# A change to a kernel

A Trainium2 kernel in raw Bass. Each change is traced through the code before it is run; then its result is given, and at the end why.

## The inputs

From the reference program:

~~~python
kernel_name = 'mk_macaron_d1_jaxref_r8_663ae5'
_drawn_inputs = setup_inputs
def setup_inputs(seed: int=0):
    np.random.seed(seed)
    _w = jnp.asarray
    def _L0_attn_setup():
        import jax, jax.numpy as jnp
        import numpy as np
        import math
        DIM_EMB = 128
        DIM_QK = 128
        DIM_V = 128
        NORM_FACT = 1.0 / math.sqrt(DIM_EMB)
        key = jax.random.key(seed)
        k0, k1, k2, k3 = jax.random.split(key, 4)
        x = jax.random.normal(k0, (4, 512, DIM_EMB), dtype=jnp.float32)
        s = 1.0 / math.sqrt(DIM_EMB)
        Wq = jax.random.uniform(k1, (DIM_QK, DIM_EMB), jnp.float32, -s, s)
        Wk = jax.random.uniform(k2, (DIM_QK, DIM_EMB), jnp.float32, -s, s)
        Wv = jax.random.uniform(k3, (DIM_V, DIM_EMB), jnp.float32, -s, s)
        return {'x': x, 'Wq': Wq, 'Wk': Wk, 'Wv': Wv}
    _L0_attn_in = _L0_attn_setup()
    def _L0_ffn_setup():
        import jax, jax.numpy as jnp
        import numpy as np
        TOP_K = 8
        key = jax.random.key(seed)
        ks = jax.random.split(key, 6)
        B, S, D, F, E = (2, 128, 128, 64, 64)
        x = jax.random.normal(ks[0], (B, S, D), dtype=jnp.float32)
        centroids = jax.random.normal(ks[1], (E, D), dtype=jnp.float32) * 0.05
        expert_biases = jnp.zeros((E,), dtype=jnp.float32)
        Ws_up = jax.random.normal(ks[2], (D, F), dtype=jnp.float32) / np.sqrt(D)
        Ws_down = jax.random.normal(ks[3], (F, D), dtype=jnp.float32) / np.sqrt(F)
        W_up = jax.random.normal(ks[4], (E, D, F), dtype=jnp.float32) / np.sqrt(D)
        W_down = jax.random.normal(ks[5], (E, F, D), dtype=jnp.float32) / np.sqrt(F)
        return {'x': x, 'centroids': centroids, 'expert_biases': expert_biases, 'Ws_up': Ws_up, 'Ws_down': Ws_down, 'W_up': W_up, 'W_down': W_down}
    _L0_ffn_in = _L0_ffn_setup()
    _d = {'L0_attn_x': _L0_attn_in['x'], 'L0_attn_Wq': _L0_attn_in['Wq'], 'L0_attn_Wk': _L0_attn_in['Wk'], 'L0_attn_Wv': _L0_attn_in['Wv'], 'L0_ffn_centroids': _L0_ffn_in['centroids'], 'L0_ffn_expert_biases': _L0_ffn_in['expert_biases'], 'L0_ffn_Ws_up': _L0_ffn_in['Ws_up'], 'L0_ffn_Ws_down': _L0_ffn_in['Ws_down'], 'L0_ffn_W_up': _L0_ffn_in['W_up'], 'L0_ffn_W_down': _L0_ffn_in['W_down']}
    _x0 = _d['L0_attn_x']
    _d['L0_attn_x'] = jax.random.normal(jax.random.fold_in(jax.random.key(seed), 1), (1, 2048, 128), dtype=_x0.dtype)
    del _x0
    return _d
def setup_inputs(seed=0):
    import zlib
    import numpy as np
    out = dict(_drawn_inputs(seed))
    spreads = {'L0_ffn_expert_biases': (0.0, 0.1)}
    factors = {}
    for name, (base, spread) in spreads.items():
        noise = np.random.default_rng([zlib.crc32(name.encode()), seed]).standard_normal(out[name].shape)
        drawn = base * np.exp(spread * noise) if base else spread * noise
        out[name] = jnp.asarray(drawn.astype(out[name].dtype))
    for name, factor in factors.items():
        out[name] = (out[name] * factor).astype(out[name].dtype)
    return out
~~~

## The kernel

This version passes the check below. Parts that the changes do not touch are left out, as marked.

~~~python
import itertools
from contextlib import ExitStack
import concourse.bass as bass
from concourse import mybir
F32 = mybir.dt.float32
F32R = mybir.dt.float32r
ALU = mybir.AluOpType
ACT = mybir.ActivationFunctionType
AX = mybir.AxisListType.X
P = 128
CH = 512
TPC = CH // P
EPS = 1e-5
TOP = 8
LAG = 4
NG, NGP = 3, 5
NH = 4
NB = 6
EARLY = 6
STORE = 30
GT = 2
PRE = 3
FIRST = 12
LEADS = (4, 2)
WARM = 5
T_XT, T_AFF = 12, 13
SHARE = (0, 0, 1, 7)
LOWEST = -3.4e38
TINY = 1e-15
def macaron_kernel(nc, x_d, wup_d, wdn_d, wsup_d, wsdn_d, cent_d, bias_d, wq_d, wk_d, wv_d, gates_d, out_d):
    T, D = x_d.shape
    E = cent_d.shape[1]
    F = wsup_d.shape[1]
    assert D == P and 2 * F == P and 2 * E == P and T % CH == 0
    NT = T // P
    NCH = T // CH
    PAIRS = E // 2
    UNITS = PAIRS + 1
    NQ = NT // GT
    GW = GT * P
    KB = T // CH
    NORM = 1.0 / float(D) ** 0.5
    NR = 14
    WP = 8
    PW = E * F // WP
    x_v = x_d.rearrange("(c p t) d -> p c t d", p=P, t=TPC)
    out_v = out_d.rearrange("(c p t) d -> p c t d", p=P, t=TPC)
    with ExitStack() as ctx:
        def sb(name, shape, dt=F32, stack=ctx):
            return stack.enter_context(nc.sbuf_tensor(name, shape, dt))
        def sem(name):
            return ctx.enter_context(nc.semaphore(name))
# ... lines 53 to 70 left out
        SM = E + F + 2 * D
# ... lines 72 to 80 left out
        LOADED = E + F + D
# ... lines 82 to 85 left out
        rec = sb("rec", [P, TPC, E])
# ... lines 87 to 97 left out
        biased_a, aff_a = sb("biased_a", [P, TPC, E], F32, ffn), sb("aff_a", [P, TPC, E], F32, ffn)
# ... lines 99 to 104 left out
        xnT, xn = [xnT_a, xnT_b], [xn_a, xn_b]
        biased, aff = [biased_a, biased_b], [aff_a, aff_b]
        pT = [sb("pT_hi", [P, 2, NT, GW], F32R), sb("pT_lo", [P, 2, NT, GW], F32R)]
        prow = sb("prow", [P, T])
# ... lines 109 to 113 left out
        bank = [ctx.enter_context(nc.psum_tensor(f"bank{i}", [P, CH], F32)) for i in range(4)]
        lrow = ctx.enter_context(nc.psum_tensor("lrow", [P, 4 * CH], F32))
        hid = [lrow[:, i * CH:(i + 1) * CH] for i in range(NH)]
        gate = [bank[3][:, :], bank[1][:, :]]
        yacc = [bank[0], bank[1]]
        mp, mq = bank[2], bank[3]
        tb, ob = [bank[2], bank[3]], [bank[0], bank[1]]
        s_x = [sem(f"x_in{c}") for c in range(NCH)]
        s_x0b = sem("x_in0_second_half")
        s_small, s_value, s_qk, s_bias = sem("small_in"), sem("value_in"), sem("qk_in"), sem("bias_in")
        s_eps, s_zero = sem("eps_made"), sem("cw_zeroed")
        j_out, j_aff, j_silu, j_hi, j_lo = (sem("shared_" + n) for n in ("and_aff", "aff_copied", "silu", "hi", "lo"))
        s_pad = sem("wsdn_pad_zeroed")
        f_xT, f_hi, f_lo, f_bias = (sem("first_" + n) for n in ("xT", "hi", "lo", "biased"))
        s_raw = [sem(f"raw_in{i}") for i in range(NR)]
        s_out = sem("out_stored")
        s_pool = sem("pool_step")
        s_id, s_spread = sem("ident_made"), sem("spread_made")
        s_wh, s_wl = sem("small_hi_made"), sem("small_lo_made")
        s_whi = sem("weight_piece_hi")
        s_w = sem("weight_piece_split")
        s_sel = sem("sel_piece_made")
        s_gates, s_gout = sem("gates_copied"), sem("gates_stored")
        s_wide = [sem(f"gates_spread{i}") for i in range(NB)]
        s_hid, s_gate = sem("hidden_ready"), sem("gate_ready")
# ... lines 139 to 141 left out
        s_dve = sem("dve_step")
        p_st, p_rs, p_xn, p_xT, p_hi, p_lo = (sem("p_" + n) for n in ("stats", "rstd", "xn", "xT", "hi", "lo"))
        p_aff, p_affs, p_bias, p_max, p_sil, p_top, p_w, p_inv, p_cw, p_cwT, p_cwr = (
            sem("p_" + n) for n in ("aff", "aff_read", "biased", "max", "sil", "top", "w", "inv", "cw", "cwT", "cwT_read"))
        z_y, z_yT, z_x = (sem("z_" + n) for n in ("y", "yT", "x"))
        e_y, e_yT, e_x, e_st, e_rs, e_xn, e_xT, e_hi, e_lo = (
# ... lines 148 to 155 left out
        def chunk(parts, c):
            return [a[:, c * CH:(c + 1) * CH] for a in parts]
        def proj_bank(c):
            return bank[0][:, :] if c == NCH - 1 else mq[:, :]
        def values(c, h):
            return v[h][:, c * TPC:(c + 1) * TPC, :]
        def early_unit(u, n):
            return n % NCH == 0 and 1 <= u <= EARLY
        def nth_gated(u, n):
            return n * PAIRS + u
        def nth_spread(u, n):
            return n // NCH * EARLY + u - 1
        def landed(u, n):
            slot, last = (nth_gated(u, n) - 1) % NB, nth_gated(u, n) - 1
            return sum(not early_unit(w % PAIRS + 1, w // PAIRS) for w in range(slot, last + 1, NB))
        def slot_of(u, n):
            return (nth_gated(u, n) - 1) % NB
        def place(u, n):
            return n * PAIRS + u + n // NCH
        def unit_at(U):
            f, at = divmod(U, NCH * PAIRS + 1)
            return ((at - 1) % PAIRS + 1, f * NCH + (at - 1) // PAIRS) if at else (0, f * NCH)
        def before(u, n):
            return unit_at(place(u, n) - 1)
        def joint(n):
            return n - n // NCH
        def on_pool(U):
            u, n = unit_at(U)
            return u % 3 != 0 and (u < UNITS - 1 or n % NCH < NCH - 1) and (n > 0 or u > EARLY)
        def lows(U, pool):
            return sum(on_pool(w) == pool for w in range(U + 1))
        def wait_low(eng, U):
            pool = on_pool(U)
            eng.wait_ge(s_glop if pool else s_glo, lows(U, pool))
        def flat(t):
            return t[:, :, :].rearrange("p t d -> p (t d)")
        def gated_at(U):
            if on_pool(U):
                return gated[:, (lows(U, True) - 1) % NG, :]
            return hid[U % NH]
        def low_part(eng, U):
            m = P if unit_at(U)[0] else F
            eng.wait_ge(s_ghi, U + 1)
            return eng.tensor_tensor(gpart[1][0:m, U % NGP, :], gated_at(U)[0:m, :],
                                     gpart[0][0:m, U % NGP, :].bitcast(F32), ALU.subtract)
        def wait_hid_free(eng, U):
            if on_pool(U):
                eng.wait_ge(s_gated, nth_gated(*unit_at(U)))
            else:
                wait_low(eng, U)
        def piece(k, part):
            w = (wup[part], flat(wdn[part]))[k % 2]
            return w[:, (k // 2) * PW:(k // 2 + 1) * PW]
        block = ctx.enter_context(nc.Block())
        @block.sync
        def _(sp):
            def load_x(c):
                sp.dma_start(x[:, c * TPC:(c + 1) * TPC, :], x_v[:, c, :, :]).then_inc(s_x[c], 16)
# ... lines 214 to 217 left out
            def load_piece(k):
                if k >= NR:
                    sp.wait_ge(s_w, k - NR + 1)
                src = (wup_d, wdn_d)[k % 2][:, (k // 2) * PW:(k // 2 + 1) * PW]
                sp.dma_start(raw[:, k % NR, :], src).then_inc(s_raw[k % NR], 16)
# ... lines 223 to 226 left out
            def store_gates(n):
                sp.wait_ge(s_gates, n + 1)
                sp.dma_start(gates_d[n], gates[:, :]).then_inc(s_gout, 16)
            for n in range(2 * NCH):
# ... lines 231 to 256 left out
        def _(pool):
            steps = [0]
            def link(ins):
                steps[0] += 1
                ins.then_inc(s_pool, 1)
                pool.wait_ge(s_pool, steps[0])
            def rstd(k, n, stats, done):
                pool.wait_ge(stats, n + 1)
                ve, y = (rs[:, k, i, :] for i in range(2))
                link(nc.gpsimd.tensor_scalar(ve, mv[:, k, :, 1], EPS, None, ALU.add))
                nc.gpsimd.tensor_tensor(y, ve, mhalf[:, :], ALU.pow).then_inc(done, 1)
            def piece_lo(k):
                pool.wait_ge(s_whi, k + 1)
                nc.gpsimd.tensor_tensor(piece(k, 1), raw[:, k % NR, :], piece(k, 0).bitcast(F32), ALU.subtract).then_inc(s_w, 1)
            def weights(n):
                pool.wait_ge(p_top, n + 1)
                nc.gpsimd.tensor_tensor(rec[:, :, :], rec[:, :, :], sil[:, :, :], ALU.mult).then_inc(p_w, 1)
            def normed_weights(n):
                pool.wait_ge(p_inv, n + 1)
                inv = wsum[:, 1, :].unsqueeze(2).to_broadcast([P, TPC, E])
                nc.gpsimd.tensor_tensor(cw2[:, :, 0:E], rec[:, :, :], inv, ALU.mult).then_inc(p_cw, 1)
            def value_parts(c):
                pool.wait_ge(e_xn, TPC * (c + 1))
                nc.gpsimd.tensor_copy(values(c, 0), xn2[:, :, :]).then_inc(e_vhi, 1)
                pool.wait_ge(e_vhi, c + 1)
                nc.gpsimd.tensor_tensor(values(c, 1), xn2[:, :, :], values(c, 0).bitcast(F32), ALU.subtract).then_inc(e_v, 1)
            nc.gpsimd.memset(eps[:, 0:1], EPS).then_inc(s_eps, 1)
# ... lines 284 to 291 left out
            for f in range(2):
                for c in range(NCH):
# ... lines 294 to 299 left out
                    for u in range(min(c, 1), UNITS):
                        if on_pool(place(u, n)):
                            low_part(nc.gpsimd, place(u, n)).then_inc(s_glop, 1)
                        if n == 0 and u % 2 == 0 and PRE + u // 2 < 2 * WP:
                            piece_lo(PRE + u // 2)
                        if c + 1 < NCH:
                            if u == 3:
                                rstd(0, n + 1, p_st, p_rs)
                            if u == 18:
                                weights(n + 1)
                            if u == 21:
                                normed_weights(n + 1)
                        if f == 0 and c and u == 14:
                            rstd(1, c - 1, e_st, e_rs)
                        if f == 0 and c and u == 24:
                            value_parts(c - 1)
                if f == 0:
                    value_parts(NCH - 1)
        @block.scalar
        def _(act):
            def silu_unit(u, n):
                U = place(u, n)
                m = P if u else F
                act.wait_ge(s_hid, U + 1)
                dst = hid[U % NH]
                if early_unit(u, n):
                    if nth_gated(u, n) > NB:
                        act.wait_ge(s_gated, nth_gated(u, n) - NB)
                    dst = wide[:, slot_of(u, n), :]
                nc.scalar.activation(dst[0:m, :], hid[U % NH][0:m, :], ACT.Silu).then_inc(s_silu, 1)
            def hi_unit(u, n):
                U = place(u, n)
                m = P if u else F
                if u:
                    act.wait_ge(s_gated, nth_gated(u, n))
                else:
                    act.wait_ge(s_silu, U + 1)
                if U >= NGP:
                    act.wait_ge(s_down, U - NGP + 1)
                nc.scalar.copy(gpart[0][0:m, U % NGP, :], gated_at(U)[0:m, :]).then_inc(s_ghi, 1)
            def pro_hi(n):
                act.wait_ge(p_xT, n + 1)
                nc.scalar.copy(xnT[n // NCH][0][:, n % 2, :], mp[:, :]).then_inc(p_hi, 1)
            def joint_aff(n):
                act.wait_ge(j_out, joint(n))
                nc.scalar.copy(affT[:, :], mq[0:E, :]).then_inc(j_aff, 1)
            def joint_silu(n):
                nc.scalar.activation(mq[E:P, :], mq[E:P, :], ACT.Silu).then_inc(j_silu, 1)
            def joint_hi(n):
                act.wait_ge(j_silu, joint(n))
                nc.scalar.copy(shared[E:P, :], mq[E:P, :]).then_inc(j_hi, 1)
            def pro_sil(n):
                if n == NCH:
                    act.wait_ge(p_affs, n)
                else:
                    act.wait_ge(p_bias, n)
                dst = flat(sil) if n == NCH else mp[:, 0:TPC * E]
                nc.scalar.activation(dst, flat(aff[n // NCH]), ACT.Silu).then_inc(p_sil, 1)
            def pro_cwT(n):
                act.wait_ge(p_cwT, n + 1)
                if n % NCH == 0:
                    nc.scalar.copy(cwT[:, :], mp[:, :]).then_inc(p_cwr, 1)
                if n:
                    act.wait_ge(s_gout, 16 * n)
                nc.scalar.copy(gates[:, :], mp[0:E, :]).then_inc(s_gates, 1)
            def epi_y(n):
                act.wait_ge(s_down, place(PAIRS, n) + 1)
                if n:
                    act.wait_ge(e_yT, n)
                nc.scalar.mul(yT[:, :], yacc[n % 2][:, :], 0.5).then_inc(e_y, 1)
            def last_rms():
                nc.scalar.activation(eps[:, 4:5], eps[:, 0:1], ACT.Sqrt)
                act.wait_ge(e_st, NCH)
                nc.scalar.activation(rs[:, 1, 0, :], mv[:, 1, :, 1], ACT.Sqrt, bias=eps[:, 0:1]).then_inc(e_rs, 1)
                nc.scalar.activation(eps[:, 5:6], eps[:, 0:1], ACT.Exp)
            def epi_hi(c):
                act.wait_ge(e_xT, c + 1)
                nc.scalar.copy(chunk(kT, c)[0], mq[:, :]).then_inc(e_hi, 1)
            def epi_proj_hi(c):
                act.wait_ge(e_pr, c + 1)
                nc.scalar.copy(chunk(qT, c)[0], proj_bank(c)).then_inc(e_prhi, 1)
            def turned_hi():
                act.wait_ge(w_T, 1)
                nc.scalar.copy(qT[0][:, 0:2 * D], bank[1][:, 0:2 * D]).then_inc(w_hi, 1)
            def qk_hi():
                act.wait_ge(w_A, 1)
                nc.scalar.copy(wqk[0], bank[1][:, 2 * D:3 * D]).then_inc(w_Ahi, 1)
            def piece_hi(k):
                act.wait_ge(s_raw[k % NR], 16 * (k // NR + 1))
                nc.scalar.copy(piece(k, 0), raw[:, k % NR, :]).then_inc(s_whi, 1)
            def make_sel():
                cols = spread[:, 0:2 * EARLY].bitcast(F32).rearrange("p (i e) -> p i e", e=2)
                nc.scalar.copy(sel[:, :, :, :], cols.unsqueeze(3).to_broadcast([P, EARLY, 2, F])).then_inc(s_sel, 1)
            def first_hi(h):
                act.wait_ge((f_xT, p_xT)[h], 1)
                nc.scalar.copy(xnT[0][0][:, 0, h * GW:(h + 1) * GW], (mp, mq)[h][:, 0:GW]).then_inc((f_hi, p_hi)[h], 1)
            act.dma_start(x[:, 2:TPC, :], x_v[:, 0, GT:TPC, :]).then_inc(s_x0b, 16)
            act.dma_start(rawd[0:F, :], wsdn_d).then_inc(s_value, 16)
# ... lines 398 to 406 left out
            for f in range(2):
                for c in range(NCH):
# ... lines 409 to 430 left out
                    for u in range(min(c, 1), UNITS):
# ... lines 432 to 444 left out
                            if u == 14:
                                joint_hi(n + 1)
                            if u == 16:
                                pro_sil(n + 1)
                            if u == 25:
                                pro_cwT(n + 1)
                        if c:
                            if u == 5:
                                epi_y(n - 1)
                            if f == 0 and u == 23:
                                epi_hi(c - 1)
                            if f == 0 and u == 27:
                                epi_proj_hi(c - 1)
                        if n == 0 and u == 13:
                            turned_hi()
                        if n == 0 and u == 19:
                            qk_hi()
                    if c == NCH - 1:
                        hi_unit(UNITS - 1, n)
                        if f == 0:
                            epi_y(n)
                            last_rms()
                            epi_hi(c)
                if f == 1:
                    act.wait_ge(s_down, place(PAIRS, 2 * NCH - 1) + 1)
                    act.wait_ge(e_yT, 2 * NCH - 1)
                    for h in range(2):
                        half = slice(h * GW, (h + 1) * GW)
                        nc.scalar.mul(yT[:, half], yacc[1][:, half], 0.5).then_inc(z_y, 1)
                    act.wait_ge(z_x, 2)
                    act.dma_start(out_v[:, NCH - 1, GT:TPC, :], x[:, NT - GT:NT, :]).then_inc(s_out, 16)
                    act.wait_ge(s_out, 16 * (NCH + 1))
                if f == 0:
                    def exp_bank(t, j):
                        if j == 0:
                            act.wait_ge(a_mx, t + 1)
                        if t:
                            act.wait_ge(a_t, KB * (t - 1) + j + 1)
                        nc.scalar.activation(prow[:, j * CH:(j + 1) * CH], lrow[:, j * CH:(j + 1) * CH], ACT.Exp,
                                             bias=nmax[:, t % 2:t % 2 + 1], accum_out=psums[:, t, j:j + 1]).then_inc(a_exp, 1)
                    def turn_hi(t, q):
                        act.wait_ge(a_t, 4 * t + q + 1)
                        if t // GT >= 2 and t % GT == 0 and q == 0:
                            act.wait_ge(a_o, t // GT - 1)
                        nc.scalar.copy(pT[0][:, t // GT % 2, 4 * q:4 * q + 4, t % GT * P:(t % GT + 1) * P],
                                       tb[q % 2][:, :].rearrange("p (k n) -> p k n", n=P)).then_inc(a_thi, 1)
                    def o_copy(g):
                        act.wait_ge(a_o, g + 1)
                        if g:
                            act.wait_ge(a_oT, g)
                        nc.scalar.copy(oT[0][:, :], ob[g % 2][:, 0:GW]).then_inc(a_oc, 1)
# ... lines 496 to 518 left out
        def _(dve):
            steps = [0]
            def link(ins):
                steps[0] += 1
                ins.then_inc(s_dve, 1)
                dve.wait_ge(s_dve, steps[0])
            def gate_unit(u, n):
                U = place(u, n)
# ... lines 527 to 539 left out
            def lo_unit(u, n):
                if not on_pool(place(u, n)):
                    low_part(nc.vector, place(u, n)).then_inc(s_glo, 1)
            def raw_stats(k, c, tiles):
                for i in tiles:
                    ins = nc.vector.bn_stats(stat[:, k, i, :], x[:, c * TPC + i, :])
                return ins
            def stats(k, c, done, tiles=range(TPC)):
                link(raw_stats(k, c, tiles))
                for i in range(TPC):
                    ins = nc.vector.bn_aggr(mv[:, k, i, :], stat[:, k, i, :])
                ins.then_inc(done, 1)
            def newton(k, ve, t, r):
                y = rs[:, k, 1, :]
                link(nc.vector.tensor_tensor(t, y, ve, ALU.mult))
                link(nc.vector.scalar_tensor_tensor(out=t, in0=t, scalar=-0.5, in1=y, op0=ALU.mult, op1=ALU.mult))
                link(nc.vector.scalar_tensor_tensor(out=r, in0=t, scalar=1.5, in1=y, op0=ALU.add, op1=ALU.mult))
            def normed(k, n, c, dst, ready, done, tiles):
                ve, t, r = (mp[:, TPC * E + (3 * k + i) * TPC:TPC * E + (3 * k + i + 1) * TPC] for i in range(3))
                if 0 in tiles:
                    dve.wait_ge(ready, n + 1)
                    dve.wait_ge(s_gates, n if k == 0 else n + 2)
                    link(nc.vector.tensor_scalar(ve, mv[:, k, :, 1], EPS, None, ALU.add))
                    newton(k, ve, t, r)
                for i in tiles:
                    nc.vector.scalar_tensor_tensor(out=dst[:, i, :], in0=x[:, c * TPC + i, :], scalar=mv[:, k, i, 0:1],
                                                   in1=r[:, i:i + 1].to_broadcast([P, D]), op0=ALU.subtract,
                                                   op1=ALU.mult).then_inc(done, 1)
            def attention_normed():
                dve.wait_ge(p_rs, NCH + 1)
                newton(0, *(rs[:, 0, i, :] for i in (0, 2, 3)))
                for i in range(TPC):
                    nc.vector.tensor_scalar(xn[1][:, i, :], x[:, i, :], mv[:, 0, i, 0:1],
                                            rs[:, 0, 3, i:i + 1], ALU.subtract, ALU.mult).then_inc(p_xn, 1)
            def last_normed():
                dve.wait_ge(e_rs, NCH)
                link(nc.vector.reciprocal(rs[:, 1, 3, :], rs[:, 1, 0, :]))
                for i in range(TPC):
                    nc.vector.tensor_scalar(xn2[:, i, :], x[:, NT - TPC + i, :], mv[:, 1, i, 0:1],
                                            rs[:, 1, 3, i:i + 1], ALU.subtract, ALU.mult).then_inc(e_xn, 1)
            def pro_lo(n):
                dve.wait_ge(p_hi, n + 1)
                hi, lo = (a[:, n % 2, :] for a in xnT[n // NCH])
                nc.vector.tensor_tensor(lo, mp[:, :], hi.bitcast(F32), ALU.subtract).then_inc(p_lo, 1)
            def joint_lo(n):
                dve.wait_ge(j_hi, joint(n))
                nc.vector.tensor_tensor(shared[0:F, :], mq[F:P, :], shared[F:P, :].bitcast(F32), ALU.subtract).then_inc(j_lo, 1)
            def bc(ap):
                return ap.unsqueeze(1).to_broadcast([P, TPC, E])
            def pro_aff(n, step):
                f = n // NCH
                ps = mp[:, 0:TPC * E].rearrange("p (t e) -> p t e", e=E)
                if step == 0:
                    dve.wait_ge(p_aff, n + 1)
                    link(nc.vector.tensor_scalar(rec[:, :, :], ps, 0.0, 2 * TINY, ALU.is_ge, ALU.mult))
                    nc.vector.scalar_tensor_tensor(out=aff[f][:, :, :], in0=ps, scalar=TINY, in1=rec[:, :, :],
                                                   op0=ALU.subtract, op1=ALU.add).then_inc(p_affs, 1)
                else:
                    nc.vector.tensor_tensor(biased[f][:, :, :], ps, bc(bias[:, :]), ALU.add).then_inc(p_bias, 1)
            def pro_top(n, step):
                b = biased[n // NCH]
                if step == 0:
                    dve.wait_ge(p_affs, n)
                    nc.vector.reciprocal(rec[:, :, :], aff[n // NCH][:, :, :])
                if step == 1:
                    dve.wait_ge(p_bias, n)
                    for i in range(TPC):
                        ins = nc.vector.max(top[:, i, :], b[:, i, :])
                    ins.then_inc(p_max, 1)
                if step == 2:
                    dve.wait_ge(p_max, n + 1)
                    for i in range(TPC):
                        ins = nc.vector.match_replace(rest[:, i, :], top[:, i, :], b[:, i, :], LOWEST)
                    link(ins)
                    if n == NCH:
                        out = other = rec[:, :, :]
                    else:
                        dve.wait_ge(p_sil, n + 1)
                        out, other = sil[:, :, :], mp[:, 0:TPC * E].rearrange("p (t e) -> p t e", e=E)
                    nc.vector.scalar_tensor_tensor(out=out, in0=rest[:, :, :], scalar=LOWEST, in1=other,
                                                   op0=ALU.is_equal, op1=ALU.mult).then_inc(p_top, 1)
            def first_normed():
                dve.wait_ge(p_rs, 1)
                link(nc.vector.reciprocal(rs[:, 0, 3, :], rs[:, 0, 0, :]))
                for i in range(TPC):
                    nc.vector.tensor_scalar(xn[0][:, i, :], x[:, i, :], mv[:, 0, i, 0:1],
                                            rs[:, 0, 3, i:i + 1], ALU.subtract, ALU.mult).then_inc(p_xn, 1)
            def first_lo(h):
                dve.wait_ge((f_hi, p_hi)[h], 1)
                hi, lo = (a[:, 0, h * GW:(h + 1) * GW] for a in xnT[0])
                nc.vector.tensor_tensor(lo, (mp, mq)[h][:, 0:GW], hi.bitcast(F32), ALU.subtract).then_inc((f_lo, p_lo)[h], 1)
            def first_top():
                b = biased[0]
# ... lines 633 to 644 left out
            def first_chosen():
                dve.wait_ge(p_sil, 1)
                dve.wait_ge(p_top, 1)
                nc.vector.scalar_tensor_tensor(out=rec[:, :, :], in0=rest[:, :, :], scalar=LOWEST, in1=sil[:, :, :],
                                               op0=ALU.is_equal, op1=ALU.mult).then_inc(p_w, 1)
            def chosen(n):
                dve.wait_ge(p_sil, n + 1)
                dve.wait_ge(p_top, n + 1)
                nc.vector.tensor_tensor(rec[:, :, :], rec[:, :, :], sil[:, :, :], ALU.mult).then_inc(p_w, 1)
            def first_weights(n):
                pro_sum(n)
                dve.wait_ge(p_inv, n + 1)
                inv = wsum[:, 1, :].unsqueeze(2).to_broadcast([P, TPC, E])
                few = 2 * EARLY
                nc.vector.tensor_tensor(rest[:, :, 0:few].bitcast(F32R), rec[:, :, 0:few], inv[:, :, 0:few], ALU.mult)
                link(nc.vector.tensor_tensor(cw2[:, :, 0:E], rec[:, :, :], inv, ALU.mult))
                nc.vector.tensor_tensor(cw2[:, :, E:E + few], cw2[:, :, 0:few], rest[:, :, 0:few], ALU.subtract).then_inc(p_cw, 1)
            def pro_sum(n):
                dve.wait_ge(p_w, n + 1)
                total = (mp if n else bank[0])[:, TPC * E:TPC * E + TPC] if n != NCH else wsum[:, 0, :]
                link(nc.vector.tensor_reduce(total, rec[:, :, :], AX, ALU.add))
                link(nc.vector.tensor_scalar(wsum[:, 0, :], total, 1e-8, None, ALU.add))
                nc.vector.reciprocal(wsum[:, 1, :], wsum[:, 0, :]).then_inc(p_inv, 1)
            def epi_x(n, c):
                dve.wait_ge(e_yT, n + 1)
                nc.vector.tensor_tensor(x[:, c * TPC:(c + 1) * TPC, :], x[:, c * TPC:(c + 1) * TPC, :],
                                        mq[:, :].rearrange("p (t d) -> p t d", d=D), ALU.add).then_inc(e_x, 1)
            def epi_lo(c):
                dve.wait_ge(e_hi, c + 1)
                hi, lo = chunk(kT, c)
                nc.vector.tensor_tensor(lo, mq[:, :], hi.bitcast(F32), ALU.subtract).then_inc(e_lo, 1)
            def epi_proj_lo(c):
                dve.wait_ge(e_prhi, c + 1)
                hi, lo = chunk(qT, c)
                nc.vector.tensor_tensor(lo, proj_bank(c), hi.bitcast(F32), ALU.subtract).then_inc(e_prlo, 1)
            def turned_lo():
                dve.wait_ge(w_hi, 1)
                nc.vector.tensor_tensor(qT[1][:, 0:2 * D], bank[1][:, 0:2 * D], qT[0][:, 0:2 * D].bitcast(F32), ALU.subtract).then_inc(w_lo, 1)
            def qk_lo():
                dve.wait_ge(w_Ahi, 1)
                nc.vector.tensor_tensor(wqk[1], bank[1][:, 2 * D:3 * D], wqk[0].bitcast(F32), ALU.subtract).then_inc(w_Alo, 1)
            def epi_stats(c):
                dve.wait_ge(e_x, c + 1)
                stats(1, c, e_st)
            def max_bank(t, j):
                dve.wait_ge(a_l, KB * t + j + 1)
                return nc.vector.reduce_max(pmax[:, j:j + 1], lrow[:, j * CH:(j + 1) * CH], AX)
            def row_max(t):
                if t >= 2:
                    dve.wait_ge(a_exp, KB * (t - 1))
                nc.vector.tensor_reduce(nmax[:, t % 2:t % 2 + 1], pmax[:, :], AX, ALU.max, negate=True).then_inc(a_mx, 1)
# ... lines 696 to 701 left out
            for f in range(2):
                for c in range(NCH):
# ... lines 704 to 707 left out
                            def pad_lo():
                                dve.wait_ge(s_pad, 1)
                                nc.vector.tensor_tensor(wsdn_pad[F:P, :], rawd[F:P, :], wsdn[0][F:P, :].bitcast(F32),
                                                        ALU.subtract).then_inc(s_wl, 1)
                            def small_lo(k, parts, whole, lo, hi):
                                dve.wait_ge(s_wh, k + 1)
                                nc.vector.tensor_tensor(parts[1][:, lo:hi], whole[:, lo:hi], parts[0][:, lo:hi].bitcast(F32),
                                                        ALU.subtract).then_inc(s_wl, 1)
# ... lines 716 to 726 left out
                    for u in range(min(c, 1), UNITS):
                        gate_unit(u, n)
                        if c or u > 1 - f:
                            lo_unit(*before(u, n))
                        if c + 1 < NCH:
# ... lines 732 to 738 left out
                                normed(0, n + 1, c + 1, xn[f], p_rs, p_xn, (0, 1))
                            if u == 6:
                                normed(0, n + 1, c + 1, xn[f], p_rs, p_xn, (2, 3))
                            if u == 9:
                                pro_lo(n + 1)
                            if u == 13:
                                pro_aff(n + 1, 0)
                            if u == 14:
                                pro_aff(n + 1, 1)
                            if u == 15:
                                pro_top(n + 1, 0)
                                joint_lo(n + 1)
                            if u == 16:
                                pro_top(n + 1, 1)
                            if u == 17:
                                pro_top(n + 1, 2)
                            if u == 20:
                                pro_sum(n + 1)
                        if c:
                            if u == 9:
                                epi_x(n - 1, c - 1)
                            if f == 0:
                                if u == 10:
                                    epi_stats(c - 1)
                                if u == 17:
                                    if c > 1:
                                        dve.wait_ge(e_v, c - 1)
                                    normed(1, c - 1, c - 1, xn2, e_rs, e_xn, (0, 1))
                                if u == 18:
                                    normed(1, c - 1, c - 1, xn2, e_rs, e_xn, (2, 3))
                                if u == 23:
                                    epi_lo(c - 1)
                                if u == 27:
                                    epi_proj_lo(c - 1)
                        if n == 0 and u == 14:
                            turned_lo()
                        if n == 0 and u == 20:
                            qk_lo()
                    if c == NCH - 1:
                        lo_unit(UNITS - 1, n)
                        if f == 1:
                            for h in range(2):
                                dve.wait_ge(z_yT, h + 1)
                                half = x[:, NT - TPC + h * GT:NT - TPC + (h + 1) * GT, :]
                                nc.vector.tensor_tensor(half, half, (mq, mp)[h][:, 0:GW].rearrange("p (t d) -> p t d", d=D),
                                                        ALU.add).then_inc(z_x, 1)
                        if f == 0:
# ... lines 786 to 796 left out
                    def turn_lo(t, q):
                        if t == 0 and q == 0:
                            dve.wait_ge(e_v, NCH)
                        dve.wait_ge(a_thi, 4 * t + q + 1)
                        at = (slice(None), t // GT % 2, slice(4 * q, 4 * q + 4), slice(t % GT * P, (t % GT + 1) * P))
                        nc.vector.tensor_tensor(pT[1][at], tb[q % 2][:, :].rearrange("p (k n) -> p k n", n=P),
                                                pT[0][at].bitcast(F32), ALU.subtract).then_inc(a_tlo, 1)
                    def inverse(g):
                        link(nc.vector.tensor_reduce(pinv[:, g % 2, :, 0], psums[:, GT * g:GT * (g + 1), :], AX, ALU.add))
                        link(nc.vector.reciprocal(pinv[:, g % 2, :, 1], pinv[:, g % 2, :, 0]))
                        link(nc.vector.tensor_scalar(pinv[:, g % 2, :, 0], pinv[:, g % 2, :, 1], NORM, None, ALU.mult))
                    def lo_o(g):
                        dve.wait_ge(a_oc, g + 1)
                        if g:
                            dve.wait_ge(a_oT, g)
                        nc.vector.tensor_tensor(oT[1][:, :], ob[g % 2][:, 0:GW], oT[0][:, :].bitcast(F32), ALU.subtract).then_inc(a_ol, 1)
                    def add_o(g):
                        dve.wait_ge(a_oT, g + 1)
                        inverse(g)
                        for i in range(GT):
                            ins = nc.vector.scalar_tensor_tensor(
                                out=x[:, GT * g + i, :], in0=ob[g % 2][:, GW + i * P:GW + (i + 1) * P],
                                scalar=pinv[:, g % 2, i, 0:1], in1=x[:, GT * g + i, :], op0=ALU.mult, op1=ALU.add)
                        ins.then_inc(a_x, 1)
# ... lines 821 to 858 left out
        def _(pe):
            def product(out, a, b):
                nc.tensor.matmul(out, a[0], b[1], start=True, stop=False)
                nc.tensor.matmul(out, a[1], b[0], start=False, stop=False)
                return nc.tensor.matmul(out, a[0], b[0], start=False, stop=True)
            def up(u, n):
                U = place(u, n)
                if n == 0 and u and (u - 1) % (PAIRS // WP) == 0:
                    pe.wait_ge(s_w, 2 * ((u - 1) // (PAIRS // WP)) + 1)
                if U >= NH:
                    wait_hid_free(pe, U - NH)
                w = [a[:, (u - 1) * P:u * P] for a in wup] if u else wsup
                product(hid[U % NH][0:P if u else F, :], w, [a[:, n % 2, :] for a in xnT[n // NCH]]).then_inc(s_hid, 1)
            def spread_gate(u, n):
                if early_unit(u, n):
                    if u > 2:
                        pe.wait_ge(s_gated, nth_gated(u - 2, n))
                    if u == 1:
                        pe.wait_ge(s_sel, n // NCH + 1)
                        if n:
                            pe.wait_ge(a_tlo, 4 * NT)
                    if u == 2 and n:
                        pe.wait_ge(a_x, NQ)
                    one = sel[:, u - 1, :, :].rearrange("p e f -> p (e f)")
                    nc.tensor.matmul(gate[(u + 1) % 2], one, cwT[:, :], start=True, stop=True).then_inc(s_gate, 1)
            def down(u, n):
                U = place(u, n)
# ... lines 886 to 895 left out
                nc.tensor.matmul(y, w[1], g[0], start=False, stop=False)
                nc.tensor.matmul(y, w[0], g[0], start=False, stop=(u == UNITS - 1)).then_inc(s_down, 1)
            def joint_product(n):
                pe.wait_ge(p_lo, n + 1)
                if n % NCH > 1:
                    pe.wait_ge(e_x, n - 1)
                else:
                    pe.wait_ge(s_gated, (n - 1) * PAIRS + EARLY)
                product(mq[:, :], [s[:, 0:E + F] for s in small], [a[:, n % 2, :] for a in xnT[n // NCH]]).then_inc(j_out, 1)
            def joint_turn(n):
                pe.wait_ge(j_aff, joint(n))
                for i in range(TPC):
                    ins = nc.tensor.transpose(mp[:, i * E:(i + 1) * E], affT[:, i * P:(i + 1) * P], ident[0:E, 0:E])
                ins.then_inc(p_aff, 1)
            def joint_down(n):
                if n == 1:
                    pe.wait_ge(w_Alo, 1)
                    pe.wait_ge(s_wl, 4)
                if n % NCH >= 2:
                    pe.wait_ge(e_y, n - 1)
                pe.wait_ge(j_lo, joint(n))
                y = yacc[n % 2][:, :]
                nc.tensor.matmul(y, wsdn_pad[:, :], shared[:, :], start=True, stop=False)
                nc.tensor.matmul(y, wsdn[0][:, :], shared[:, :], start=False, stop=False)
            def turn(src, ps, done):
                for i in range(TPC):
                    ins = nc.tensor.transpose(ps[:, i * P:(i + 1) * P], src[:, i * P:(i + 1) * P], ident[:, :])
                ins.then_inc(done, 1)
            def turn_tiles(src, ps, ready, n, done):
                for i in range(TPC):
                    pe.wait_ge(ready, TPC * n + i + 1)
                    ins = nc.tensor.transpose(ps[:, i * P:(i + 1) * P], src[:, i, :], ident[:, :])
                ins.then_inc(done, 1)
            def pro_xT(n):
                if n:
                    pe.wait_ge(s_gates, n)
                if n % NCH:
                    pe.wait_ge(p_xn, TPC * (n + 1))
                turn_tiles(xn[n // NCH], mp, p_xn, n, p_xT)
            def pro_aff(n):
                pe.wait_ge(p_lo, n + 1)
                for i in range(TPC):
                    ins = product(mp[:, i * E:(i + 1) * E], [a[:, n % 2, i * P:(i + 1) * P] for a in xnT[n // NCH]], cen)
                ins.then_inc(p_aff, 1)
            def pro_cw(n):
                pe.wait_ge(p_cw, n + 1)
                if n % NCH == 0:
                    turn(flat(cw2), mp, p_cwT)
                else:
                    for i in range(TPC):
                        ins = nc.tensor.transpose(mp[0:E, i * P:(i + 1) * P], cw2[:, i, 0:E], ident[:, :])
                    ins.then_inc(p_cwT, 1)
            def epi_yT(n):
                pe.wait_ge(e_y, n + 1)
                pe.wait_ge(j_lo, joint(n + 1))
                if 0 < n < NCH:
                    pe.wait_ge(e_prlo, n)
                elif n == 0:
                    pe.wait_ge(s_gated, EARLY)
                else:
                    pe.wait_ge(e_x, n)
                turn(yT, mq, e_yT)
            def epi_xT(c):
                pe.wait_ge(j_lo, min(c + 2, NCH - 1))
                turn_tiles(xn2, mq, e_xn, c, e_xT)
            def epi_proj(c):
                pe.wait_ge(e_lo, c + 1)
                product(proj_bank(c), wqk, chunk(kT, c)).then_inc(e_pr, 1)
            def turn_weights():
                pe.wait_ge(s_qk, 16 * 2)
                pe.wait_ge(s_gated, EARLY)
                for i in range(2):
                    ins = nc.tensor.transpose(bank[1][:, i * D:(i + 1) * D], raw_qk[:, i * D:(i + 1) * D], ident[:, :])
                ins.then_inc(w_T, 1)
            def qk_weights():
                pe.wait_ge(w_lo, 1)
                product(bank[1][:, 2 * D:3 * D], wqT, wkT).then_inc(w_A, 1)
            def keep_warm(times):
                for _ in range(times):
                    nc.tensor.matmul(bank[0][:, 0:GW], ident[:, :], ident[:, :].unsqueeze(1).to_broadcast([P, GW // P, P]),
                                     start=True, stop=True)
            def logits(t, j):
                if t:
                    pe.wait_ge(a_exp, KB * (t - 1) + j + 1)
                product(lrow[:, j * CH:(j + 1) * CH], [a[:, t * P:(t + 1) * P] for a in qT],
                        [a[:, j * CH:(j + 1) * CH] for a in kT]).then_inc(a_l, 1)
            def first_xT():
                for i in range(TPC):
                    h, at = i // GT, i % GT * P
                    pe.wait_ge(p_xn, i + 1)
                    ins = nc.tensor.transpose((mp, mq)[h][:, at:at + P], xn[0][:, i, :], ident[:, :])
                    if i % GT == GT - 1:
                        ins.then_inc((f_xT, p_xT)[h], 1)
            def first_aff():
                pe.wait_ge(s_wl, 1)
                for i in range(TPC):
                    pe.wait_ge((f_lo, p_lo)[i // GT], 1)
                    ins = product(bank[0][:, i * E:(i + 1) * E], [a[:, 0, i * P:(i + 1) * P] for a in xnT[0]], cen)
                ins.then_inc(p_aff, 1)
            def stay_awake(times):
                for _ in range(times):
                    nc.tensor.matmul(bank[1][:, 0:GW], ident[:, :], ident[:, :].unsqueeze(1).to_broadcast([P, GW // P, P]),
                                     start=True, stop=True)
            pe.wait_ge(s_id, 1)
            stay_awake(WARM)
            for f in range(2):
                for c in range(NCH):
# ... lines 1003 to 1014 left out
                    for u in range(min(c, 1), UNITS):
# ... lines 1016 to 1022 left out
                        if n or u != 3:
                            spread_gate(u, n)
                        if u > LAG or u == LAG and c == 0:
                            down(u - LAG, n)
                        elif c:
# ... lines 1028 to 1034 left out
                                joint_product(n + 1)
                            if u == 13:
                                joint_turn(n + 1)
                            if u == 24:
                                pro_cw(n + 1)
                        if c:
                            if u == 8:
                                epi_yT(n - 1)
                            if f == 0:
                                if u == 22:
                                    epi_xT(c - 1)
                                if u == 26:
                                    epi_proj(c - 1)
                        if n == 0 and u == 12:
                            turn_weights()
                        if n == 0 and u == 18:
                            qk_weights()
                    if c == NCH - 1:
                        for u in range(UNITS - LAG, UNITS):
                            down(u, n)
                        if f == 0:
# ... lines 1056 to 1058 left out
                        if f == 1:
                            pe.wait_ge(e_x, 2 * NCH - 1)
                            for h in range(2):
                                pe.wait_ge(z_y, h + 1)
                                for i in range(GT):
                                    at = (h * GT + i) * P
                                    ins = nc.tensor.transpose((mq, mp)[h][:, i * P:(i + 1) * P], yT[:, at:at + P], ident[:, :])
                                ins.then_inc(z_yT, 1)
                        if f == 0:
# ... lines 1068 to 1077 left out
                    def turn_p(t, q):
                        pe.wait_ge(a_exp, KB * t + q + 1)
                        if 4 * t + q >= 2:
                            pe.wait_ge(a_tlo, 4 * t + q - 1)
                        if q == 0 and t == T_XT:
                            pe.wait_ge(p_lo, NCH + 1)
                        if q == 0 and t == T_AFF:
                            pe.wait_ge(p_bias, NCH)
                        turn(prow[:, q * CH:(q + 1) * CH], tb[q % 2], a_t)
# ... lines 1087 to 1102 left out
                    def turn_o(g):
                        pe.wait_ge(a_ol, g + 1)
                        for i in range(GT):
                            ins = product(ob[g % 2][:, GW + i * D:GW + (i + 1) * D],
                                          [a[:, i * P:(i + 1) * P] for a in oT], wv)
                        ins.then_inc(a_oT, 1)
# ... lines 1109 to 1140 left out
def kernel(L0_attn_x, L0_attn_Wq, L0_attn_Wk, L0_attn_Wv, L0_ffn_centroids, L0_ffn_expert_biases,
# ... lines 1142 to 1163 left out
    args = [nc.dram_tensor("in_" + n, a.shape, mybir.dt.from_np(a.dtype), kind="ExternalInput").ap() for n, a in arrays.items()]
    gates = nc.dram_tensor("gates_dram", (2 * (b * s // CH), e, CH), F32, kind="Internal").ap()
    out = nc.dram_tensor("out_dram", (b * s, d), F32, kind="ExternalOutput").ap()
# ... lines 1167 to 1170 left out
~~~

## The check

Each version is built for the chip and then run in the instruction-level simulator with its race detector on. The run must end, and the outputs must be finite and agree with the reference within bounds. A version can fail by a data race, a semaphore race, a deadlock, NaN or inf, wrong values, a read of memory that it has not written, or a refusal by the build. The simulator fills memory that was never written with NaN and refuses most reads of bytes that still belong to an earlier tile. The race detector takes semaphore waits and drains, with what follows from them, as order. Queue order serves between TensorE's matmuls and transposes, except in the row-tile case below; on another engine it does not order a compute instruction's write after an earlier compute instruction's read, whatever the distance. It also counts as data races, when nothing orders them, two engines on one PSUM bank and 32-partition quadrant, reads included; two matmuls from different row tiles of one tiling mode into one bank and quadrant; and two Pool instructions in which different Q7 cores both read or both write the same 16 partitions, the cores being counted from each operand's start partition. A wait on an engine's compute instruction covers its earlier compute instructions. Most reads of SBUF or PSUM bytes last written under another tensor's name are refused, padding included.

## Change 1, to the kernel above

~~~diff
--- before.py
+++ after.py
@@ -123,6 +123,7 @@
         s_small, s_value, s_qk, s_bias = sem("small_in"), sem("value_in"), sem("qk_in"), sem("bias_in")
         s_eps, s_zero = sem("eps_made"), sem("cw_zeroed")
         j_out, j_aff, j_silu, j_hi, j_lo = (sem("shared_" + n) for n in ("and_aff", "aff_copied", "silu", "hi", "lo"))
+        p_rec = sem("p_reciprocal")
         s_pad = sem("wsdn_pad_zeroed")
         f_xT, f_hi, f_lo, f_bias = (sem("first_" + n) for n in ("xT", "hi", "lo", "biased"))
         s_raw = [sem(f"raw_in{i}") for i in range(NR)]
@@ -181,7 +182,9 @@
             return n - n // NCH
         def on_pool(U):
             u, n = unit_at(U)
-            return u % 3 != 0 and (u < UNITS - 1 or n % NCH < NCH - 1) and (n > 0 or u > EARLY)
+            if n == 0 and u < 25:
+                return u > EARLY and u % 2 == 1
+            return u == 15 or u % 3 != 0 and (u < UNITS - 1 or n % NCH < NCH - 1)
         def lows(U, pool):
             return sum(on_pool(w) == pool for w in range(U + 1))
         def wait_low(eng, U):
@@ -309,9 +312,9 @@
                                 weights(n + 1)
                             if u == 21:
                                 normed_weights(n + 1)
-                        if f == 0 and c and u == 14:
+                        if f == 0 and c and u == 12:
                             rstd(1, c - 1, e_st, e_rs)
-                        if f == 0 and c and u == 24:
+                        if f == 0 and c and u == 27:
                             value_parts(c - 1)
                 if f == 0:
                     value_parts(NCH - 1)
@@ -451,9 +454,9 @@
                         if c:
                             if u == 5:
                                 epi_y(n - 1)
-                            if f == 0 and u == 23:
+                            if f == 0 and u == 27:
                                 epi_hi(c - 1)
-                            if f == 0 and u == 27:
+                            if f == 0 and u == 31:
                                 epi_proj_hi(c - 1)
                         if n == 0 and u == 13:
                             turned_hi()
@@ -596,6 +599,9 @@
                                                    op0=ALU.subtract, op1=ALU.add).then_inc(p_affs, 1)
                 else:
                     nc.vector.tensor_tensor(biased[f][:, :, :], ps, bc(bias[:, :]), ALU.add).then_inc(p_bias, 1)
+            def reciprocal(n, half):
+                some = slice(half * GT, (half + 1) * GT)
+                nc.vector.reciprocal(rec[:, some, :], aff[n // NCH][:, some, :]).then_inc(p_rec, 1)
             def pro_top(n, step):
                 b = biased[n // NCH]
                 if step == 0:
@@ -745,8 +751,10 @@
                                 pro_aff(n + 1, 0)
                             if u == 14:
                                 pro_aff(n + 1, 1)
+                                reciprocal(n + 1, 0)
                             if u == 15:
-                                pro_top(n + 1, 0)
+                                reciprocal(n + 1, 1)
+                            if u == 24:
                                 joint_lo(n + 1)
                             if u == 16:
                                 pro_top(n + 1, 1)
@@ -760,15 +768,15 @@
                             if f == 0:
                                 if u == 10:
                                     epi_stats(c - 1)
-                                if u == 17:
+                                if u == 20:
                                     if c > 1:
                                         dve.wait_ge(e_v, c - 1)
                                     normed(1, c - 1, c - 1, xn2, e_rs, e_xn, (0, 1))
-                                if u == 18:
+                                if u == 21:
                                     normed(1, c - 1, c - 1, xn2, e_rs, e_xn, (2, 3))
-                                if u == 23:
+                                if u == 27:
                                     epi_lo(c - 1)
-                                if u == 27:
+                                if u == 32:
                                     epi_proj_lo(c - 1)
                         if n == 0 and u == 14:
                             turned_lo()
@@ -1041,9 +1049,9 @@
                             if u == 8:
                                 epi_yT(n - 1)
                             if f == 0:
-                                if u == 22:
+                                if u == 26:
                                     epi_xT(c - 1)
-                                if u == 26:
+                                if u == 30:
                                     epi_proj(c - 1)
                         if n == 0 and u == 12:
                             turn_weights()
~~~

### Trace

1. The hunks in order:
- New semaphore `p_rec`.
- `on_pool`: for n == 0 and u < 25, only odd u above 6; otherwise unit 15 joins the pool. This selects `s_glop` or `s_glo`, and a `gated` slot or a `hid` bank.
- Pool: `rstd(1)` u 14→12, `value_parts` 24→27.
- ACT: `epi_hi` 23→27, `epi_proj_hi` 27→31 (`mq`, `kT`, `qT`).
- DVE: new `reciprocal(n, half)`, reading half of `aff[f]`, writing half of `rec`, incrementing `p_rec`.
- DVE call sites: `pro_top(n + 1, 0)` at u 15 goes. `reciprocal` runs at 14 and 15. `joint_lo` moves 15→24.
- DVE: `normed(1)` 17/18→20/21, `epi_lo` 23→27, `epi_proj_lo` 27→32.
- PE: `epi_xT` 22→26, `epi_proj` 26→30.

2. `on_pool` at n = 0: pool units are 7, 9, ..., 23, then 25, 26, 28, 29, 31, 32. In later chunks the run 13, 14, 15, 16, 17 is all pool, five in a row against NG = 3 slots. Can the slots jam? Both `gated_at` and the low waits use `lows`, so indices and counts follow the new predicate. Pool's low of unit 13 needs only `s_ghi` for 13, which needs `s_gated` for 13, issued before gate 16. No cycle appears from that. The slot wait in `gate_unit` is left out, so its form is not judged.

3. Pool moves. `rstd(1, c - 1, ...)` at u = 12 waits `e_st` ≥ c, given by `epi_stats(c - 1)` on DVE at u = 10. That DVE step needs `e_x`, from `epi_x` at u = 9. Nothing there needs Pool at 12 or later. `value_parts(c - 1)` at 27 waits `e_xn` ≥ 4c, given at DVE u 20 and 21. The rewrite of `xn2` in the next chunk waits `e_v` ≥ c - 1. Both waits are satisfiable.

4. `joint_lo` at 24 and bank `mq`. `joint_product(n + 1)` fills `mq`. ACT takes `affT` and `shared`, and DVE reads `mq[F:P]` at u = 24. The next PE writer is `epi_xT(c - 1)` at u = 26, which waits `j_lo` ≥ min(c + 1, NCH - 1). For c = 1, n + 1 = 2 makes that 2, incremented at u = 24 of this chunk. For c = 3 it is 3, already reached. `epi_yT` at u = 8 of the next chunk and `joint_down` wait `j_lo` too. Closed by those waits, with no cycle.

5. `mq` at the end of a chunk. `epi_xT` 26, `epi_hi`/`epi_lo` 27, `epi_proj` 30, `epi_proj_hi` 31, `epi_proj_lo` 32. UNITS = 33, so u = 32 is still reached. `epi_proj` waits `e_lo`, and the next `epi_yT` waits `e_prlo` ≥ n. The chain remains ordered.

6. `normed(1)` at 20/21 keeps `ve, t, r` in `mp` columns 268 and up. `s_gates` ≥ c + 1 comes from the previous chunk. Does PE's `pro_cw(n + 1)` at u = 24 overwrite `r` too early? Its own wait is `p_cw`, from Pool after `p_inv`. `pro_sum` increments `p_inv` at DVE u = 20, now before `normed(1)` rather than after. So `p_cw` no longer covers these reads. Another PE wait may: `up` waits for the unit NH = 4 back. With a lead of 2 at u = 24 that is unit 22, a pool unit, so `s_gated` for 22, issued after the reads at u = 21. The printed lines do not show the lead used, so this stays possible only.

7. The reciprocal. At u = 13 `pro_aff(n + 1, 0)` runs `link(tensor_scalar(rec...))`, then a `scalar_tensor_tensor` that reads all of `rec` as in1, writes `aff[f]` and increments `p_affs`. The link orders only the first of the two. In the old code `dve.wait_ge(p_affs, n)` stood at the head of `pro_top(n, 0)`, before `reciprocal` read `aff` and overwrote `rec`. The new function has no wait.

8. Does anything between u = 13 and the u = 14 reciprocal supply that order? Take c = 0, n = 0, preparing chunk 1:
- After the `aff` writer, DVE issues `gate_unit(14, 0)`.
- Next is `lo_unit(13, 0)`, but 13 is odd and above 6, so it is on the pool and DVE does nothing. In later chunks 13 % 3 = 1, again pool.
- Next is `pro_aff(1, 1)`, one `tensor_tensor` with no wait.
- Then comes `reciprocal(1, 0)`.

A covering wait has to lead back, directly or through another engine, to `p_affs` or a later DVE instruction. The first later one is gate 14 itself. ACT's hi copy and Pool's low of unit 13 depend on `s_gated` for 13, before the `aff` write. The new `p_rec` is waited on nowhere printed, and signals the wrong instruction anyway. Part of `gate_unit` is left out, so an internal link there cannot be excluded, but no printed line shows one.

9. Consequence. The reciprocal writes `rec` tiles 0 and 1 while the earlier instruction's read of them is unordered. The check states that VectorE queue order does not order a write after an earlier read at any distance. It also reads `aff` written two or three instructions earlier with no wait. The Trainium skill's VectorE page says the pipeline drain does not make a same-engine read after write safe. One intervening op removes the stale read in its measurement, but that does not answer the write after a read. The u = 15 half has the same pair unless `gate_unit(15)` or `lo_unit` of unit 14 supplies a wait. For n = 0, unit 14 is even, so DVE waits `s_ghi` for 14, whose copy waits on gate 14, a DVE instruction after the `aff` writer. That half is ordered there, while half 0 is not.

10. Later readers: Pool's `weights` waits `p_top`, issued after both reciprocals, so values would normally be right. The attention path still calls its own code for n = NCH. No shape or memory rule is broken, since the half slices are SBUF float32 with matching shapes.

11. Forecast: the unordered overwrite of `rec` by `reciprocal(1, 0)`, first met in chunk 0 on every schedule, should be reported as a data race. The `mp` overlap in step 6 is second and only possible. No deadlock was found.

Verdict before the run: it fails with a data race (chance of passing: 12 in 100).

### Result

The version failed with a data race.

~~~text
RaceCondition: Single-core race (core 0)
READ(aff_a) without proper synchronization with prior op WRITE(aff_a) which is DVE instruction #78, but this READ is only synchronized with DVE instructions through #77.
Prior Instruction I-3247 : DVE TensorScalarPtr wait:S[dve_step]>=11 out=[dt.float32@aff_a_set:[[256, 128], [1, 256]]] in=[dt.float32@bank2_set:[[512, 128], [1, 256]], 0.000000000000001, dt.float32@rec_set:[[256, 128], [1, 256]]] op0=AluOpType.subtract reverse0=False op1=AluOpType.add reverse1=False apply_transpose=False is_tensor_scalar_addr=False is_scalar_tensor_tensor=True is_tensor_tensor_scan=False negate_second_output=False  update:S[p_aff_read]++1
Current Instruction I-3252 : DVE Reciprocal out=[dt.float32@rec_set:[[256, 128], [1, 128]]] in=[dt.float32@aff_a_set:[[256, 128], [1, 128]]]  update:S[p_reciprocal]++1
~~~

## Trying a fix

Steps 7 to 9 found this. I-3252 is `reciprocal(1, 0)` reading `aff_a`; I-3247, DVE instruction #78, is its unwaited writer, which increments `p_aff_read`. The reader is ordered only through #77. A wait inside `reciprocal` must cover #78, for both halves and every `n`.

~~~diff
--- before.py
+++ after.py
@@ -602,4 +602,5 @@
             def reciprocal(n, half):
                 some = slice(half * GT, (half + 1) * GT)
+                dve.wait_ge(p_affs, n)
                 nc.vector.reciprocal(rec[:, some, :], aff[n // NCH][:, some, :]).then_inc(p_rec, 1)
             def pro_top(n, step):
~~~

The argument is `n + 1`, and `p_affs` reaches that count when its `aff` write ends, as in the old `pro_top(n, 0)`. The wait orders both the read of `aff` and the overwrite of `rec`. The increment is issued at unit 13, before either half, so no cycle arises. The remaining risk is a race hidden so far: `r` in `mp` against `pro_cw` at unit 24, or a slot wait in left-out lines. The printed waits on gated units probably cover the first. Chance of passing: 82 in 100.

The patched version failed with a data race.

~~~text
PsumBankConflict: PSUM bank conflict (core 0): PE WRITE(bank2) and the earlier DVE READ(bank2) both use PSUM bank 2, partitions 0-31, and nothing orders them: the earlier instruction is DVE instruction #200 and engine PE is only synchronized with DVE instructions through #191. Two engines may not access one 2048-byte PSUM bank within the same 32-partition quadrant at the same time, reads included and whether or not their bytes overlap (here partitions 0-127 on DVE and 0-63 on PE): the bank is one single-ported RAM per partition and the hardware does not arbitrate. On trn2 the NEFF runs to completion and NRT reports TRAINIUM_NC_ERROR_TYPE_PSUM_COLLISION (NRT_EXEC_COMPLETED_WITH_ERR, code 1004), a colliding read can return corrupted data and a colliding Activation or DVE write is mostly dropped; measured for every pairing of a PE write, an Activation read or write and a DVE read or write in one block, clean across quadrants and across banks. Order the two with a semaphore wait, or put them on different banks. (neuron-cc's scheduler fences such pairs, in a pass concourse does not run; T
~~~

### A second try, on top of the first

The first fault is gone, and one that it hid now shows: the overlap that step 6 called possible. Bank 2 is `mp`. The PE write on partitions 0-63 fits `pro_cw`, which fills `mp[0:E, ...]` at unit 24. It waits for `p_cw`, which follows `p_inv`. Change 1 moved `normed(1)` from units 17 and 18 to 20 and 21, behind `pro_sum`. Likely, with one instruction in `gate_unit(21, 1)`, #191 is the one that increments `p_inv`; then #192 to #195 make `ve`, `t` and `r`, #196 and #197 serve tiles 0 and 1, #198 is the gate, and #199 and #200 serve tiles 2 and 3, reading `r` in `mp`. The message is cut at its end. PE needs a wait for `e_xn` at `pro_cw`; waiting there keeps the new schedule. For argument `n`, the chunk normed beside it is `n - 2`, so the count is `TPC * (n - 1)`.

~~~diff
--- before.py
+++ after.py
@@ -949,4 +949,6 @@
             def pro_cw(n):
                 pe.wait_ge(p_cw, n + 1)
+                if 1 < n < NCH:
+                    pe.wait_ge(e_xn, TPC * (n - 1))
                 if n % NCH == 0:
                     turn(flat(cw2), mp, p_cwT)
~~~

Each tile increments `e_xn`, so the count covers every read of `r` before PE writes `mp`, and ACT follows through `p_cwT`. In chunk 1 the argument is 2 and the count is 4; in chunk 2 they are 3 and 8. DVE issues these at unit 21, needing nothing from PE's unit 24 or later, and `epi_xT` waits for the same counts at unit 26, so a deadlock is unlikely. The moved `mq` steps look ordered; a clash in left-out lines is the remaining risk. Chance of passing: 84 in 100.

The patched version passed the check.

The run confirms both waits together in the simulator; it was not run on a chip, and the second try's matching of numbers #191 to #200 to code lines was not tested. The patch cures both faults. Half 1 follows half 0's wait on DVE, so its own wait adds nothing. "probably cover the first" was false, as the second message showed. Reading `gate_unit(21, 1)` as one instruction guessed at left-out lines. `pro_cw` in chunks 1 and 2 can no longer overlap `normed(1)`.

## Why change 1 failed

Queue position on DVE does not synchronise a read with an earlier write. The removed `pro_top(n + 1, 0)` had supplied the wait for `p_affs`. The Trainium skill's VectorE page measured that one intervening DVE op removes the stale read; `pro_aff(1, 1)` stands between, so likely only the checker objects to that read.

The check, like the skill's PSUM page, forbids two engines on one bank and quadrant at once. Before the change, `p_inv` came after `normed(1)`, so `p_cw` covered it.

The trace in hindsight. The forecast was right. Steps 7 and 8 decided it: the lost `p_affs` wait, with no substitute at n = 0. The result settles the `gate_unit` doubt for this pair.

Step 11 is inexact in "unordered overwrite of `rec` by `reciprocal(1, 0)`, first met": the reported pair is the read of `aff_a` after its write, which step 9 gave second place. The missing wait is the same.

Step 6 rightly saw that `p_cw` no longer covers the `mp` reads, but the substitute it offered, `up` waiting for unit 22, did not hold: the second message shows PE without that order. The patched version closes it with `e_xn` in `pro_cw`.

To carry over. When a helper call is replaced by a split or moved version, list the waits at the head of the old helper and find each one, or another wait that gives the same order, before the new first read or write that needs it, even when both instructions are on the Vector engine. When a step moves past a semaphore increment, find which waits on that increment had covered it.
